# A change to a kernel

A Trainium2 kernel in raw Bass. Each change is traced through the code before it is run; then its result is given, and at the end why.

## The inputs

From the reference program:

~~~python
kernel_name = 'mk_seq_postln_d1_jaxref_r8_047b36'
_drawn_inputs = setup_inputs
def setup_inputs(seed: int=0):
    np.random.seed(seed)
    _w = jnp.asarray
    def _L0_attn_setup():
        import jax, jax.numpy as jnp
        import numpy as np
        B, T, C = (4, 256, 128)
        NH = 16
        HS = C // NH
        key = jax.random.key(seed)
        k1, k2, k3, k4, k5 = jax.random.split(key, 5)
        s_in = 1.0 / np.sqrt(C)
        x = jax.random.normal(k1, (B, T, C), dtype=jnp.float32)
        w_attn = jax.random.normal(k2, (C, 3 * C), dtype=jnp.float32) * s_in
        b_attn = jnp.zeros((3 * C,), dtype=jnp.float32)
        w_proj = jax.random.normal(k3, (C, C), dtype=jnp.float32) * s_in
        b_proj = jnp.zeros((C,), dtype=jnp.float32)
        return {'x': x, 'w_attn': w_attn, 'b_attn': b_attn, 'w_proj': w_proj, 'b_proj': b_proj}
    _L0_attn_in = _L0_attn_setup()
    def _L0_ffn_setup():
        import jax, jax.numpy as jnp
        import numpy as np
        DIM = 128
        def _reference_tuple_inner(x, W_r, W_k, W_v, mu_r, mu_k):
            B, T, C = x.shape
            x_prev = jnp.concatenate([jnp.zeros((B, 1, C), x.dtype), x[:, :-1, :]], axis=1)
            xr = mu_r * x + (1.0 - mu_r) * x_prev
            xk = mu_k * x + (1.0 - mu_k) * x_prev
            r = jax.nn.sigmoid(jnp.einsum('btc,dc->btd', xr, W_r))
            k = jnp.einsum('btc,dc->btd', xk, W_k)
            k_act = jnp.square(jax.nn.relu(k))
            out = r * jnp.einsum('btc,dc->btd', k_act, W_v)
            new_state = x[:, -1, :]
            return (out, new_state)
        key = jax.random.key(seed)
        ks = jax.random.split(key, 6)
        B, T, C = (8, 256, DIM)
        x = jax.random.normal(ks[0], (B, T, C), dtype=jnp.float32)
        s = 1.0 / np.sqrt(C)
        W_r = jax.random.uniform(ks[1], (C, C), jnp.float32, -s, s)
        W_k = jax.random.uniform(ks[2], (C, C), jnp.float32, -s, s)
        W_v = jax.random.uniform(ks[3], (C, C), jnp.float32, -s, s)
        mu_r = jax.random.uniform(ks[4], (C,), jnp.float32)
        mu_k = jax.random.uniform(ks[5], (C,), jnp.float32)
        return {'x': x, 'W_r': W_r, 'W_k': W_k, 'W_v': W_v, 'mu_r': mu_r, 'mu_k': mu_k}
    _L0_ffn_in = _L0_ffn_setup()
    _d = {'L0_attn_x': _L0_attn_in['x'], 'L0_attn_w_attn': _L0_attn_in['w_attn'], 'L0_attn_b_attn': _L0_attn_in['b_attn'], 'L0_attn_w_proj': _L0_attn_in['w_proj'], 'L0_attn_b_proj': _L0_attn_in['b_proj'], 'L0_ffn_W_r': _L0_ffn_in['W_r'], 'L0_ffn_W_k': _L0_ffn_in['W_k'], 'L0_ffn_W_v': _L0_ffn_in['W_v'], 'L0_ffn_mu_r': _L0_ffn_in['mu_r'], 'L0_ffn_mu_k': _L0_ffn_in['mu_k']}
    _x0 = _d['L0_attn_x']
    _d['L0_attn_x'] = jax.random.normal(jax.random.fold_in(jax.random.key(seed), 1), (8, 512, 128), dtype=_x0.dtype)
    del _x0
    return _d
def setup_inputs(seed=0):
    import zlib
    import numpy as np
    out = dict(_drawn_inputs(seed))
    spreads = {'L0_attn_b_attn': (0.0, 0.1), 'L0_attn_b_proj': (0.0, 0.1)}
    factors = {'L0_ffn_W_r': 3.02, 'L0_ffn_mu_r': 6.064}
    for name, (base, spread) in spreads.items():
        noise = np.random.default_rng([zlib.crc32(name.encode()), seed]).standard_normal(out[name].shape)
        drawn = base * np.exp(spread * noise) if base else spread * noise
        out[name] = jnp.asarray(drawn.astype(out[name].dtype))
    for name, factor in factors.items():
        out[name] = (out[name] * factor).astype(out[name].dtype)
    return out
~~~

## The kernel

This version passes the check below. Parts that the changes do not touch are left out, as marked.

~~~python
from contextlib import ExitStack
import concourse.bass as bass
from concourse import mybir
F32 = mybir.dt.float32
BF16 = mybir.dt.bfloat16
U32 = mybir.dt.uint32
ALU = mybir.AluOpType
ACT = mybir.ActivationFunctionType
P = 128
NB, T, C = 8, 512, 128
NH = 16
HD = C // NH
NT = T // P
HG = 4
SLOTS = NH // HG
SCALE = float(HD) ** -0.5
EPS = 1e-5
LOWEST = -3.4e38
# ... lines 19 to 51 stand in the diff
SHARED_BANK = dict.fromkeys("maxT0 xT q Y1 maxT1 proj v maxT2 Y0 kT maxT3 kv wT".split(), 0) | \
    dict.fromkeys("k ynT x1T r bp".split(), 1)
def shared_uses():
    n, at = [0, 0], {}
    for name in HEAD_ORDER:
        n[SHARED_BANK[name]] += 1
        at[-1, name] = n[SHARED_BANK[name]]
    for b in range(NB):
        for name in SHARED_ORDER:
            prev_missing = b == 0 and name in ("Y1", "ynT", "proj", "x1T", "kT", "r", "kv")
            next_missing = b == NB - 1 and name in ("xT", "q", "k", "v", "maxT3")
# ... lines 63 to 67 left out
        at[NB, name] = n[SHARED_BANK[name]]
    return at
SHARED_USES = shared_uses()
LOOP_FROM, LOOP_TO = 2, 6
def shared_use(name, b):
    if isinstance(b, int):
        return SHARED_USES[b, name]
    first = SHARED_USES[LOOP_FROM, name]
    per = SHARED_USES[LOOP_FROM + 1, name] - first
    return (b - LOOP_FROM) * per + first
def wait(eng, sem, value):
    if not isinstance(value, int) or value > 0:
        eng.wait_ge(sem, value)
def wait_apart(eng, sem, value, passed):
    wait(eng, sem, value)
    if not isinstance(value, int):
        eng.sem_inc(passed, 1)
def block_kernel(nc, x, w_attn, b_attn, w_proj, b_proj, W_r, W_k, W_v, mu_r, mu_k, out):
    with ExitStack() as ctx:
        def sb(name, shape, dt=F32):
            return ctx.enter_context(nc.sbuf_tensor(name, shape, dt))
# ... lines 89 to 91 left out
        ident_b = sb("ident_b", [P, P], BF16)
        mask_wide = sb("mask_wide", [P, T])
        neg_one = sb("neg_one", [2 * NH, T], BF16)
        zero_b = sb("zero_b", [2 * NH, T], BF16)
        w_in = sb("w_in", [P, 3 * C])
# ... lines 97 to 100 left out
        w_ffnT = sb("w_ffnT", [P, 3, C])
        b_q = sb("b_q", [P, 1])
        b_k = sb("b_k", [P, 1])
        b_v = sb("b_v", [P, 1])
        b_v_wide = sb("b_v_wide", [P, P])
        b_o = sb("b_o", [P, C])
        b_out = sb("b_out", [P, C])
        mu = [sb(f"mu{i}", [P, 1]) for i in range(2)]
        mu_rest = [sb(f"mu_rest{i}", [P, 1]) for i in range(2)]
        exponent = sb("exponent", [P, NT])
        x_in = [sb(f"x_in{i}", [P, NT, C]) for i in range(2)]
        x_res = [sb(f"x_res{i}", [P, NT, C]) for i in range(2)]
        xT = sb("xT", [P, T])
        q_part = sb("q_part", [P, 3, T], BF16)
# ... lines 115 to 122 stand in the diff
        h1 = sb("h1", [P, NT, C])
        x1 = sb("x1", [P, NT, C])
        mix_cur = [sb(f"mix_cur{i}", [P, T]) for i in range(2)]
        mix_prev = [sb(f"mix_prev{i}", [P, T]) for i in range(2)]
        mixT = [sb(f"mixT{i}", [P, T]) for i in range(2)]
        gate = sb("gate", [P, NT, C])
        relu = sb("relu", [P, T])
        kact = sb("kact", [P, T])
        gated = sb("gated", [P, NT, C])
        h2 = sb("h2", [P, NT, C])
        o_sb = sb("o_sb", [P, NT, C])
        stats = [sb(f"stats{i}", [P, NT, 6]) for i in range(2)]
        mv = [sb(f"mv{i}", [P, NT, 2]) for i in range(2)]
        var_eps = [sb(f"var_eps{i}", [P, NT]) for i in range(2)]
        rstd = [sb(f"rstd{i}", [P, NT]) for i in range(2)]
# ... lines 138 to 145 stand in the diff
        rden = sb("rden", [P, NT, HG, 2])
        def bank_of(name):
            return ctx.enter_context(nc.psum_tensor(name, [P, T], F32))
        mx_ps = [bank_of(f"mx_ps{i}") for i in range(MX_BANKS)]
        ex_ps = [bank_of(f"ex_ps{i}") for i in range(EX_BANKS)]
        pv_ps = bank_of("pv_ps")
        sh_ps = [bank_of(f"sh_ps{i}") for i in range(2)]
        w_in_loaded, w_loaded = sem("w_in_loaded"), sem("w_loaded")
        b_qk_loaded, vecs_loaded = sem("b_qk_loaded"), sem("vecs_loaded")
# ... lines 155 to 158 left out
        consts_v = sem("consts_v")
        ones_stacked = [sem(f"ones_stacked{i}") for i in range(2)]
        q_stacked, k_stacked = sem("q_stacked"), sem("k_stacked")
        rows_stacked = sem("rows_stacked")
        mx_full, mx_read = sem("mx_full"), sem("mx_read")
        ex_full, exp_done = sem("ex_full"), sem("exp_done")
        m_hi, m_parts = sem("m_hi"), sem("m_parts")
        causal = sem("causal")
# ... lines 167 to 170 left out
        mid = [sem("q_mid"), sem("k_mid")]
# ... lines 172 to 188 left out
        passed_v, passed_g, passed_s = sem("passed_v"), sem("passed_g"), sem("passed_s")
# ... lines 190 to 220 left out
        ynT_ps = x1T_ps = kv_ps = [mx_ps[0], ex_ps[0]]
        proj_ps = kT_ps = [mx_ps[1], ex_ps[1]]
        r_ps = [mx_ps[2], pv_ps]
        HALF = T // 2
        half_tiles = lambda half: range(half * NT // 2, (half + 1) * NT // 2)
        half_cols = lambda half: slice(half * HALF, (half + 1) * HALF)
        in_bank = lambda t: slice(t * P % HALF, t * P % HALF + P)
        block = ctx.enter_context(nc.Block())
        @block.sync
        def _(sp):
            def stack(which, part, b, par):
# ... lines 232 to 257 stand in the diff
            sp.dma_start(b_v[:, :], b_attn[2 * C:3 * C].rearrange("(p a) -> p a", a=1)).then_inc(vecs_loaded, 16)
            sp.dma_start(b_o[:, :], b_proj.partition_broadcast(P)).then_inc(vecs_loaded, 16)
# ... lines 260 to 273 stand in the diff
                for g in range(SLOTS):
                    if g == 0:
                        if not fixed(b) or b >= 2:
                            wait_read(sp, "proj", b - 1)
                        sp.dma_start(x_res[par][:, :, :], x_d[b]).then_inc(xres_loaded[par], 16)
                    if exists(b, g + 1):
                        if g < SLOTS - 1:
# ... lines 281 to 283 left out
                    if g == 0 and has_next(b):
                        for part in range(2):
                            for which in range(2):
                                stack(which, part, b + 1, 1 - par)
# ... lines 288 to 292 left out
                    if g == 3 and (not fixed(b) or b + 2 < NB):
                        wait_read(sp, "xT", b - 1)
                        sp.dma_start(x_in[par][:, :, :], x_d[b + 2]).then_inc(xin_loaded[par], 16)
            over_sequences(sp, body)
            store(NB - 2)
            for half in range(2):
                tiles = half_tiles(half)
                sp.wait_ge(o_done, (NB - 1) * NT + tiles.stop)
                sp.dma_start(out_d[NB - 1][:, tiles.start:tiles.stop, :], o_sb[:, tiles.start:tiles.stop, :]
                             ).then_inc(stored, 16)
            sp.wait_ge(stored, 16 * (NB + 1))
        @block.tensor
        def _(pe):
            mm = pe.matmul
# ... lines 307 to 310 left out
            def transpose4(name, b, src):
                ps, full = bank(name, b)
                for t in range(NT):
                    last = pe.transpose(ps[:, t * P:(t + 1) * P], src(t), ident[:, :])
                last.then_inc(full, 1)
            def product4(name, b, lhs, rhs):
                ps, full = bank(name, b)
                for t in range(NT):
                    last = mm(ps[:, t * P:(t + 1) * P], lhs[:, t * P:(t + 1) * P], rhs, start=True, stop=True)
                last.then_inc(full, 1)
            def product(name, b, lhs, rhs):
                ps, full = bank(name, b)
                mm(ps[:, :], lhs, rhs, start=True, stop=True).then_inc(full, 1)
            def x_transposed(step_b, b, par):
                wait(pe, xin_loaded[par], (b // 2 + 1) * 16 if fixed(b) else (b - par) * 8 + 16)
                transpose4("xT", step_b, lambda t: x_in[par][:, t, :])
            def queries(step_b):
                wait_read(pe, "xT", step_b)
                product("q", step_b, w_q[:, :], xT[:, :])
            def keys(step_b):
                product("k", step_b, w_k[:, :], xT[:, :])
            def values(step_b):
                product4("v", step_b, xT, w_in[:, 2 * C:3 * C])
            def maxima(b, par, g, u):
# ... lines 335 to 345 stand in the diff
            def logits(b, par, g, u):
                if u == 0:
                    wait(pe, rows_stacked, b * (SLOTS * 16) + (g * 16 + 16))
                (ps, before), at = ex_bank(b, g, u), 0
# ... lines 350 to 358 stand in the diff
            def max_transposed(name, step_b, b, g):
# ... lines 360 to 370 stand in the diff
                    wait_read(pe, "v", b - 1)
# ... lines 372 to 380 stand in the diff
                transpose4(name, step_b, lambda t: yT[:, t * P:(t + 1) * P])
            def attention_transposed(step_b):
                wait_read(pe, "Y1", step_b)
                transpose4("ynT", step_b, lambda t: yn[:, t, :])
            def project(step_b):
                wait_read(pe, "ynT", step_b)
                product4("proj", step_b, ynT, w_o[:, :])
            def x1_transposed(step_b, b):
                wait(pe, x1_done, b * NT + NT)
                transpose4("x1T", step_b, lambda t: x1[:, t, :])
            def ffn_in(step_b, b):
                wait(pe, mixed, b * 2 + 1)
                product("kT", step_b, w_ffnT[:, 1, :], mixT[1][:, :])
# ... lines 394 to 401 left out
            pe.wait_ge(consts_v, 3)
# ... lines 403 to 406 left out
            ps, full = bank("wT", -1)
            for w in range(3):
                last = pe.transpose(ps[:, w * P:(w + 1) * P], w_ffn[:, w, :], ident[:, :])
            last.then_inc(full, 1)
            pe.wait_ge(consts_v, 5)
            ps, full = bank("bp", -1)
            mm(ps[:, 0:C], b_v_wide[:, :], w_o[:, :], start=True, stop=True).then_inc(full, 1)
            pe.wait_ge(consts_g, 7)
            pe.wait_ge(ones_stacked[0], 16)
            for u in range(MX_UNITS):
                maxima(0, 0, 0, u)
            for u in range(MX_UNITS):
                maxima(0, 0, 1, u)
                if u == 3:
                    max_transposed("maxT3", -1, 0, 0)
            pe.wait_ge(ones_stacked[1], 16)
# ... lines 423 to 430 stand in the diff
                            else:
# ... lines 432 to 440 stand in the diff
                        if at == PE_AT["Y0"]:
                            back_to_rows("Y0", b, b, 0)
                        if has_next(b):
                            if at == PE_AT["xT"]:
                                x_transposed(b, b + 1, 1 - par)
                            if at == PE_AT["q"]:
                                queries(b)
                            if at == PE_AT["k"]:
                                keys(b)
                            if at == PE_AT["v"]:
                                values(b)
                        if has_prev(b):
                            if at == PE_AT["Y1"]:
                                back_to_rows("Y1", b, b - 1, 1)
                            if at == PE_AT["ynT"]:
                                attention_transposed(b)
                            if at == PE_AT["proj"]:
                                project(b)
                            if at == PE_AT["x1T"]:
                                x1_transposed(b, b - 1)
                            if at == PE_AT["kT"]:
                                ffn_in(b, b - 1)
                            if at == PE_AT["r"]:
                                ffn_gate(b, b - 1)
                            if at == PE_AT["kv"]:
# ... lines 466 to 472 stand in the diff
                pe.wait_ge(yn_half, half + 1)
                for t in half_tiles(half):
                    last = pe.transpose(ynT_ps[half][:, in_bank(t)], yn[:, t, :], ident[:, :])
                last.then_inc(ynT_half, 1)
            for half in range(2):
                pe.wait_ge(ynT_copied, half + 1)
                for t in half_tiles(half):
                    last = mm(proj_ps[half][:, in_bank(t)], ynT[:, t * P:(t + 1) * P], w_o[:, :], start=True, stop=True)
                last.then_inc(proj_half, 1)
            for half in range(2):
                pe.wait_ge(x1_done, last_b * NT + half_tiles(half).stop)
                for t in half_tiles(half):
                    last = pe.transpose(x1T_ps[half][:, in_bank(t)], x1[:, t, :], ident[:, :])
                last.then_inc(x1T_half, 1)
            for half in range(2):
# ... lines 488 to 492 left out
                for t in half_tiles(half):
                    last = mm(r_ps[half][:, in_bank(t)], mixT[0][:, t * P:(t + 1) * P], w_ffnT[:, 0, :],
                              start=True, stop=True)
                last.then_inc(r_half, 1)
            for half in range(2):
                pe.wait_ge(kact_half, half + 1)
                for t in half_tiles(half):
                    last = mm(kv_ps[half][:, in_bank(t)], kact[:, t * P:(t + 1) * P], w_ffnT[:, 2, :],
                              start=True, stop=True)
                last.then_inc(kv_half, 1)
        @block.scalar
        def _(act):
            def copy(name, b, dst, cols=T):
                ps, read = wait_full(act, name, b)
                act.activation(dst, ps[0:dst.shape[0], 0:cols], ACT.Copy).then_inc(read, 1)
            def exps(b, g, u):
                if u == 0:
# ... lines 510 to 516 stand in the diff
                else:
                    dst = probs[g % 2][:, h, PCOL[t]:PCOL[t] + T]
                act.activation(dst, src, ACT.Exp, scale=SCALE).then_inc(exp_done, 1)
            def max_rows(name, step_b, n):
                wait(act, rows_stacked, n * 16)
                copy(name, step_b, m_rows[:, :])
            def sums(b, j):
                wait(act, pv_done, b * SLOTS + (2 * j + 2))
                if j == 1:
                    wait_full(act, "Y0", b)
                elif has_prev(b):
                    wait_full(act, "Y1", b)
                act.activation(yT[:, :], pv_ps[:, :], ACT.Copy).then_inc(yT_done, 1)
            q_and_k = (("q", q_part, q_rest, b_q), ("k", k_part, k_rest, b_k))
            def highs(i, step_b, b):
                name, part, _, bias = q_and_k[i]
                wait(act, (q_stacked, k_stacked)[i], b * (Q_DMAS, K_DMAS)[i])
                ps, _ = wait_full(act, name, step_b)
                act.activation(part[:, 0, :], ps[:, :], ACT.Identity, bias=bias[:, 0:1]).then_inc(high[i], 1)
            def mids(i, step_b, b):
                name, part, rest, _ = q_and_k[i]
                wait_read(act, name, step_b)
                act.activation(part[:, 1, :], rest[:, :], ACT.Copy).then_inc(mid[i], 1)
            def values(step_b, b, par):
                wait(act, pv_done, b * SLOTS - SLOTS)
                ps, read = wait_full(act, "v", step_b)
                dst = vals[par][:, :, :, :].rearrange("p t (i s) w -> p (t i) s w", s=2)
                src = ps[:, :].rearrange("p (i s d) -> p i s d", s=2, d=HD)
                for s in range(2):
                    last = act.activation(dst[:, :, s, s * HD:(s + 1) * HD], src[:, :, s, :], ACT.Copy)
                last.then_inc(read, 1)
            def share(i, step_b, b):
                wait(act, mixed, b * 2)
                ps, read = wait_full(act, "x1T", step_b)
# ... lines 551 to 553 left out
                else:
                    act.activation(mix_prev[m][:, 1:T], ps[:, 0:T - 1], ACT.Copy, scale=mu_rest[m][:, 0:1]
                                   ).then_inc(key_shares if i == 1 else read, 1)
            def ffn_normed(b, tiles):
                wait(act, stored, b * 16)
                wait(act, shift_ready, b + 1)
                for t in tiles:
                    act.activation(o_sb[:, t, :], h2[:, t, :], ACT.Identity, scale=rstd[1][:, t:t + 1],
                                   bias=shift[:, t:t + 1]).then_inc(o_done, 1)
            def rectify(step_b):
                ps, read = wait_full(act, "kT", step_b)
                act.activation(relu[:, :], ps[:, :], ACT.Relu).then_inc(read, 1)
            def gates(step_b):
                ps, read = wait_full(act, "r", step_b)
# ... lines 568 to 574 stand in the diff
            mids(1, -1, 0)
            act.wait_ge(consts_g, 10)
            values(-1, 0, 0)
            copy("wT", -1, w_ffnT[:, :, :].rearrange("p w c -> p (w c)"), 3 * C)
            max_rows("maxT3", -1, 0)
            act.wait_ge(consts_g, 14)
            act.wait_ge(consts_v, 7)
# ... lines 582 to 589 stand in the diff
                        if not fixed(b) or b >= 2:
                            if at == ACT_AT["norm2"]:
                                ffn_normed(b - 2, (0, 1))
                            if at == ACT_AT["norm2b"]:
                                ffn_normed(b - 2, (2, 3))
                        if at == ACT_AT["sums0"]:
                            sums(b, 0)
                        if at == ACT_AT["sums1"] and has_prev(b):
                            sums(b - 1, 1)
                        if has_next(b):
                            if at == ACT_AT["xT"]:
                                copy("xT", b, xT[:, :])
                            for i, name in enumerate(("q", "k")):
# ... lines 603 to 622 left out
            for half in range(2):
                cols = half_cols(half)
                act.wait_ge(ynT_half, half + 1)
                act.activation(ynT[:, cols], ynT_ps[half][:, 0:HALF], ACT.Copy).then_inc(ynT_copied, 1)
            for half in range(2):
                first, n = (1, HALF) if half == 0 else (HALF + 1, HALF - 1)
                act.wait_ge(x1T_half, half + 1)
                for i in (1, 0):
                    act.activation(mix_prev[i][:, first:first + n], x1T_ps[half][:, 0:n], ACT.Copy,
                                   scale=mu_rest[i][:, 0:1]).then_inc(prev_half, 1)
            for half in range(2):
                tiles, cols = half_tiles(half), half_cols(half)
                act.wait_ge(kT_half, half + 1)
                act.activation(relu[:, cols], kT_ps[half][:, 0:HALF], ACT.Relu).then_inc(relu_half, 1)
                act.wait_ge(r_half, half + 1)
                act.activation(gate[:, tiles.start:tiles.stop, :],
                               r_ps[half][:, 0:HALF].rearrange("p (t c) -> p t c", c=C), ACT.Tanh, scale=0.5
                               ).then_inc(gate_half, 1)
        @block.vector
        def _(dve):
# ... lines 643 to 652 stand in the diff
                last.then_inc(mx_read, 1)
            def max_parts(b, g, before, before_b):
                s, m = b * SLOTS + g, m_max[g % 2]
# ... lines 656 to 664 stand in the diff
                wait(dve, low[i], b)
                ps, read = wait_full(dve, name, step_b)
                dve.scalar_tensor_tensor(out=rest[:, :], in0=ps[:, :], scalar=bias[:, 0:1], in1=part[:, 0, :],
                                         op0=ALU.add, op1=ALU.subtract).then_inc(read, 1)
            def normalise(name, step_b, b, j):
                ps, read = wait_full(dve, name, step_b)
                y = ps[:, :].rearrange("p (t h w) -> p (t h) w", t=NT, h=HG)
                r = rden[:, :, :, :].rearrange("p t h s -> p (t h) s")
                dve.reciprocal(r, y[:, :, 2 * HD:2 * HD + 2]).then_inc(rden_done, 1)
                wait(dve, rden_done, b * PAIRS + (j + 1))
                if j == 0 and has_prev(b):
                    wait_full(dve, "ynT", step_b)
                dst = yn[:, :, :].rearrange("p t (h g d) -> p (t h) g d", h=HG, d=HD)[:, :, 2 * j:2 * j + 2, :]
                dve.tensor_tensor(dst, y[:, :, 0:2 * HD].rearrange("p i (s d) -> p i s d", s=2),
                                  r.unsqueeze(3).to_broadcast([P, NT * HG, 2, HD]), ALU.mult).then_inc(read, 1)
# ... lines 680 to 687 left out
            def normed(i, b, src, dst, done, tiles):
                wait(dve, rstd_ready[i], b + 1)
                for t in tiles:
                    dve.tensor_scalar(dst[:, t, :], src[:, t, :], mv[i][:, t, 0:1], rstd[i][:, t:t + 1],
                                      ALU.subtract, ALU.mult).then_inc(done, 1)
            def attention_added(step_b, b, par):
                wait(dve, xres_ready, b + 1)
                wait(dve, x1_done, b * NT)
                ps, read = wait_full(dve, "proj", step_b)
                dve.tensor_tensor(h1[:, :, :], ps[:, :].rearrange("p (t c) -> p t c", t=NT), x_res[par][:, :, :],
                                  ALU.add).then_inc(read, 1)
            def attention_statistics(step_b, b, tiles=range(NT)):
                wait_read(dve, "proj", step_b)
# ... lines 701 to 706 left out
            def ffn_gated(step_b, b):
                wait(dve, o_done, b * NT)
                ps, read = wait_full(dve, "kv", step_b)
                wait_read(dve, "r", step_b)
                dve.scalar_tensor_tensor(out=gated[:, :, :], in0=gate[:, :, :], scalar=1.0,
                                         in1=ps[:, :].rearrange("p (t c) -> p t c", t=NT),
                                         op0=ALU.add, op1=ALU.mult).then_inc(read, 1)
            def ffn_added(step_b, b):
                wait_read(dve, "kv", step_b)
                dve.scalar_tensor_tensor(out=h2[:, :, :], in0=gated[:, :, :], scalar=0.5, in1=x1[:, :, :],
                                         op0=ALU.mult, op1=ALU.add).then_inc(h2_done, 1)
            def ffn_statistics(b, tiles=range(NT)):
                wait(dve, h2_done, b + 1)
# ... lines 720 to 736 stand in the diff
                dve.wait_ge(mid[i], 1)
                dve.tensor_tensor(part[:, 2, :], rest[:, :], part[:, 1, :], ALU.subtract).then_inc(low[i], 1)
            dve.memset(q_st[1][:, :, :].bitcast(U32), 0).then_inc(consts_v, 1)
            ps, read = wait_full(dve, "bp", -1)
            dve.tensor_tensor(b_out[:, :], ps[:, 0:C], b_o[:, :], ALU.add).then_inc(read, 1)
            dve.wait_ge(mask_ready, 2)
            for g in range(2):
                for u in range(MX_UNITS):
                    reduce_maxima(0, g, u)
                max_parts(0, g, "maxT3" if g else None, -1)
            def body(b, par):
                for g in range(SLOTS):
                    for step in range(STEPS):
# ... lines 750 to 795 left out
            y_ps, _ = wait_full(dve, "Y1", NB)
            y = y_ps[:, :].rearrange("p (t h w) -> p (t h) w", t=NT, h=HG)
            rec = rden[:, :, :, :].rearrange("p t h s -> p (t h) s")
            dve.reciprocal(rec, y[:, :, 2 * HD:2 * HD + 2]).then_inc(rden_done, 1)
            dve.wait_ge(rden_done, NB * PAIRS)
            for half in range(2):
                part = slice(half * NT * HG // 2, (half + 1) * NT * HG // 2)
# ... lines 803 to 806 left out
            def sum_statistics(i, half, total, total_done):
                tiles = half_tiles(half)
# ... lines 809 to 811 left out
                dve.wait_ge(bn[i], last_b * NT + tiles.stop)
                for t in tiles:
                    dve.bn_aggr(mv[i][:, t, :], stats[i][:, t, :]).then_inc(mean_var[i], 1)
            def half_normed(i, half, total, dst, done):
                dve.wait_ge(rstd_ready[i], last_b + half + 1)
                for t in half_tiles(half):
                    dve.tensor_scalar(dst[:, t, :], total[:, t, :], mv[i][:, t, 0:1], rstd[i][:, t:t + 1],
                                      ALU.subtract, ALU.mult).then_inc(done, 1)
            dve.wait_ge(xres_ready, NB)
            for half in range(2):
                tiles = half_tiles(half)
                dve.wait_ge(proj_half, half + 1)
                dve.tensor_tensor(h1[:, tiles.start:tiles.stop, :],
                                  proj_ps[half][:, 0:HALF].rearrange("p (t c) -> p t c", c=C),
                                  x_res[last_b % 2][:, tiles.start:tiles.stop, :], ALU.add).then_inc(h1_half, 1)
# ... lines 827 to 840 left out
            for half in range(2):
                tiles = half_tiles(half)
                here = slice(tiles.start, tiles.stop)
                dve.wait_ge(kv_half, half + 1)
                dve.wait_ge(gate_half, half + 1)
                dve.scalar_tensor_tensor(out=gated[:, here, :], in0=gate[:, here, :], scalar=1.0,
                                         in1=kv_ps[half][:, 0:HALF].rearrange("p (t c) -> p t c", c=C),
                                         op0=ALU.add, op1=ALU.mult).then_inc(gated_half, 1)
                dve.wait_ge(gated_half, half + 1)
                dve.scalar_tensor_tensor(out=h2[:, here, :], in0=gated[:, here, :], scalar=0.5, in1=x1[:, here, :],
                                         op0=ALU.mult, op1=ALU.add).then_inc(h2_half, 1)
                sum_statistics(1, half, h2, h2_half)
            dve.wait_ge(stored, 16 * last_b)
            for half in range(2):
# ... lines 855 to 866 stand in the diff
                pool.tensor_tensor(part[:, 2, :], rest[:, :], part[:, 1, :], ALU.subtract).then_inc(low[i], 1)
            def residual_biased(b, par):
                wait(pool, xres_loaded[par], (b // 2 + 1) * 16 if fixed(b) else (b - par) * 8 + 16)
                pool.tensor_tensor(x_res[par][:, :, :], x_res[par][:, :, :],
                                   b_out[:, :].unsqueeze(1).to_broadcast([P, NT, C]), ALU.add).then_inc(xres_ready, 1)
            def deviations(i, b):
                wait(pool, mean_var[i], b * NT + NT)
                wait_apart(pool, (x1_done, o_done)[i], b * NT, passed_g)
# ... lines 875 to 883 left out
            def mix(i, step_b, b):
                if i == 1:
                    wait(pool, key_shares, b + 1)
                else:
                    wait_read(pool, "x1T", step_b)
                if has_prev(b):
                    wait_full(pool, ("r", "kT")[i], step_b - 1)
                pool.tensor_tensor(mixT[i][:, :], mix_cur[i][:, :], mix_prev[i][:, :], ALU.add).then_inc(mixed, 1)
            def ones_column(par):
                dst = vals[par][:, :, :, :].rearrange("p t (i s) w -> p (t i) s w", s=2)
                for s in range(2):
                    pool.memset(dst[:, :, s, 2 * HD + s:2 * HD + s + 1], 1.0).then_inc(consts_g, 1)
            def squares(step_b):
                wait_read(pool, "kT", step_b)
# ... lines 898 to 900 left out
            pool.affine_select(out=ident[:, :], in_=ident[:, :], compare_op=ALU.not_equal, fill=1.0, base=0,
                               pattern=[[-1, P]], channel_multiplier=1).then_inc(consts_g, 1)
            pool.memset(neg_one[:, :], -1.0).then_inc(consts_g, 1)
            pool.memset(zero_b[:, :], 0.0).then_inc(consts_g, 1)
            pool.memset(k_st[0][:, :, :].bitcast(U32), 0).then_inc(consts_g, 1)
            pool.memset(ident_b[:, :], 0.0).then_inc(consts_g, 1)
            pool.wait_ge(consts_g, 6)
            pool.affine_select(out=ident_b[:, :], in_=ident_b[:, :], compare_op=ALU.not_equal, fill=1.0, base=0,
                               pattern=[[-1, P]], channel_multiplier=1).then_inc(consts_g, 1)
            pool.memset(mask_wide[:, :], 0.0).then_inc(mask_ready, 1)
            pool.wait_ge(mask_ready, 1)
            pool.affine_select(out=mask_wide[:, T - P:T], in_=mask_wide[:, T - P:T], compare_op=ALU.is_ge,
                               fill=MASKED, base=0, pattern=[[-1, P]], channel_multiplier=1).then_inc(mask_ready, 1)
# ... lines 914 to 916 left out
            pool.memset(k_st[1][:, :, :].bitcast(U32), 0).then_inc(consts_g, 1)
# ... lines 918 to 938 left out
                    if at == POOL_AT["mix1"]:
                        mix(1, b, b - 1)
                    if at == POOL_AT["mix0"]:
                        mix(0, b, b - 1)
                    if at == POOL_AT["squares"]:
                        squares(b)
# ... lines 945 to 953 stand in the diff
            deviations(1, last_b - 1)
            for i in range(2):
                for half in range(2):
                    tiles = half_tiles(half)
                    here = slice(tiles.start, tiles.stop)
                    pool.wait_ge(mean_var[i], last_b * NT + tiles.stop)
# ... lines 960 to 977 left out
    shape = inputs["L0_attn_x"].shape
# ... lines 979 to 982 left out
~~~

## The check

Each version is built for the chip and then run in the instruction-level simulator with its race detector on. The run must end, and the outputs must be finite and agree with the reference within bounds. A version can fail by a data race, a semaphore race, a deadlock, NaN or inf, wrong values, a read of memory that it has not written, or a refusal by the build. The simulator fills memory that was never written with NaN and refuses most reads of bytes that still belong to an earlier tile.

## Change 1, to the kernel above

~~~diff
--- before.py
+++ after.py
@@ -19,33 +19,44 @@
 MASKED = -1e30
 Q_PARTS = (0, 0, 0, 1, 1, 2)
 K_PARTS = (0, 1, 2, 0, 1, 0)
-MAX_ROW = len(Q_PARTS) * HD
+BANDS = 8
+MAX_BAND, MAX_STEP = len(Q_PARTS), 32
 PAIRS = SLOTS // 2
+SIDES = 2
+STACKED = NH // SIDES
 VW = 32
 PCOL = (0, 512, 1024, 896)
 PW = 1280
-EX_PAIR = ([(0, 1), (0, 3)], [(1, 0)], [(0, 0)], [(0, 2), (1, 2)], [(1, 1), (1, 3)])
-MX_PAIR = ([(0, 2)], [(0, 3)], [(1, 3)], [(0, 0), (1, 0)], [(1, 2)], [(0, 1), (1, 1)])
-EX_FILLS = [[(2 * p + h, t) for h, t in fill] for p in range(HG // 2) for fill in EX_PAIR]
-MX_FILLS = [[(2 * p + h, t) for h, t in fill] for p in range(HG // 2) for fill in MX_PAIR]
+def fills(whole, halves, shared, first):
+    sides = (first, 1 - first)
+    return [(s, [(2 * s + p, t) for t in tiles]) for tiles in (whole, halves) for p in range(HG // 2) for s in sides] + \
+        [(s, [(2 * s + p, shared) for p in range(HG // 2)]) for s in sides]
+EX_FILLS = fills((0,), (1, 3), 2, 0)
+MX_FILLS = fills((3,), (2, 0), 1, 1)
 EX_UNITS, MX_UNITS = len(EX_FILLS), len(MX_FILLS)
+ZERO_AFTER = ((0, 4), (1, 8), (3, 8), (2, 10))
+PV_ORDER = [t for t, _ in ZERO_AFTER]
 STEPS = MX_UNITS
-NO_EX = (7, 8)
-EX_AT = {step: u for u, step in enumerate(s for s in range(STEPS) if s not in NO_EX)}
-PV_AT = {1: 0, 3: 1, 7: 2, 9: 3}
-PE_AT = {"maxT0": 2, "xT": 4, "q": 7, "k": 10, "Y1": 12, "maxT1": 16, "ynT": 17, "proj": 20, "v": 23, "maxT2": 26,
-         "x1T": 30, "Y0": 35, "kT": 38, "maxT3": 41, "r": 42, "kv": 44}
-ACT_AT = {"maxT0": 2, "xT": 4, "q": 6, "sums1": 9, "k": 11, "q_mid": 12, "k_mid": 15, "maxT1": 16, "ynT": 16, "norm2":
-          20, "norm2b": 23, "v": 25, "maxT2": 26, "share0": 31, "share1": 32, "sums0": 33, "share2": 36, "share3": 37,
-          "kT": 38, "maxT3": 40, "r": 41}
-DVE_AT = {"aggregates2": 0, "q": 10, "Y1": 11, "k": 12, "add1": 20, "stats1": 22, "stats1b": 22, "aggregates1": 23,
-          "norm1b": 26, "norm1": 27, "Y0": 35, "gated": 44, "add2": 46, "stats2": 47, "stats2b": 47}
+PV_AT = {1: 0, 3: 1, 6: 2, 8: 3}
+PE_AT = {"maxT0": 2, "xT": 3, "q": 6, "k": 8, "Y1": 10, "maxT1": 13, "ynT": 14, "proj": 16, "v": 19, "maxT2": 22,
+         "x1T": 25, "Y0": 29, "kT": 32, "maxT3": 34, "r": 35, "kv": 37}
+ACT_AT = {"maxT0": 2, "xT": 3, "q": 5, "sums1": 8, "k": 9, "q_mid": 10, "k_mid": 13, "maxT1": 13, "ynT": 13, "norm2":
+          16, "norm2b": 19, "v": 21, "maxT2": 22, "share0": 26, "share1": 27, "sums0": 28, "share2": 30, "share3": 31,
+          "kT": 32, "maxT3": 33, "r": 34}
+DVE_AT = {"aggregates2": 0, "q": 8, "Y1": 9, "k": 10, "add1": 16, "stats1": 18, "stats1b": 18, "aggregates1": 19,
+          "norm1b": 22, "norm1": 23, "Y0": 29, "gated": 37, "add2": 38, "stats2": 39, "stats2b": 39}
 POOL_AT = {"deviations2": 0, "residual": 1, "q_low": 2, "k_low": 3, "deviations1": 6, "mix1": 7, "mix0": 9, "squares":
            9}
 MX_BANKS = 3
+MX_BANK = (0, 1, 2, 0, 1, 2, 0, 1, 2, 1)
 EX_BANKS = 2
 def head_of(g, h):
     return h * SLOTS + g
+def mx_age(u):
+    return next(n for n in range(1, MX_UNITS) if MX_BANK[(u - n) % MX_UNITS] == MX_BANK[u])
+def side_of(g, h):
+    s, p = divmod(h, HG // 2)
+    return slice(s * P // SIDES, (s + 1) * P // SIDES), p * SLOTS + g
 SHARED_ORDER = sorted(PE_AT, key=PE_AT.get)
 HEAD_ORDER = "xT q k v wT bp maxT3".split()
 TAIL_ORDER = ["Y1"]
@@ -115,8 +126,8 @@
         k_part = sb("k_part", [P, 3, T], BF16)
         q_rest = sb("q_rest", [P, T])
         k_rest = sb("k_rest", [P, T])
-        q_st = [sb(f"q_st{i}", [P, NH, T], BF16) for i in range(2)]
-        k_st = [sb(f"k_st{i}", [P, NH, T], BF16) for i in range(2)]
+        q_st = [sb(f"q_st{i}", [P, STACKED, T], BF16) for i in range(2)]
+        k_st = [sb(f"k_st{i}", [P, STACKED, T], BF16) for i in range(2)]
         vals = [sb(f"vals{i}", [P, NT, NH, VW]) for i in range(2)]
         yn = sb("yn", [P, NT, C])
         ynT = sb("ynT", [P, T])
@@ -138,8 +149,8 @@
         neg_mean = sb("neg_mean", [P, NT])
         shift = sb("shift", [P, NT])
         m_max = [sb(f"m_max{i}", [P, NT, HG]) for i in range(2)]
-        masked = [sb(f"masked{i}", [P, T]) for i in range(len(MX_PAIR))]
-        m_part = sb("m_part", [P, NT, 2, HG], BF16)
+        masked = [sb(f"masked{i}", [P, T]) for i in range(6)]
+        m_part = sb("m_part", [P, NT, SIDES, 2, HG // 2], BF16)
         m_rows = sb("m_rows", [2 * HG, T], BF16)
         probs = [sb(f"probs{i}", [P, HG, PW]) for i in range(2)]
         yT = sb("yT", [P, T])
@@ -232,26 +243,26 @@
                 if part == 0:
                     wait_apart(sp, exp_done, (b - 1) * (SLOTS * EX_UNITS), passed_s)
                 if which == 0 and part == 0:
-                    sp.dma_start(q_st[par][MAX_ROW:MAX_ROW + 2, :, :], zero_b[:, :]).then_inc(q_stacked, 16)
+                    sp.dma_start(q_st[par][MAX_BAND::MAX_STEP, :, :], zero_b[:, :]).then_inc(q_stacked, 16)
                 st, part_of, sem_of = ((q_st[par], q_part, q_stacked), (k_st[par], k_part, k_stacked))[which]
                 wait(sp, (high, mid, low)[part][which], b + 1)
                 for band, band_part in enumerate((Q_PARTS, K_PARTS)[which]):
                     if band_part == part:
-                        sp.dma_start(st[band * HD:(band + 1) * HD, :, :], part_of[:, part, :]).then_inc(sem_of, 16)
+                        sp.dma_start(st[band::BANDS, :, :], part_of[:, part, :]).then_inc(sem_of, 16)
             def stack_maxima(b, par, g, step_b, name):
                 wait_read(sp, name, step_b)
-                first = head_of(g, 0)
-                sp.dma_start(q_st[par][MAX_ROW:MAX_ROW + 2, first::SLOTS, :],
+                sp.dma_start(q_st[par][MAX_BAND::MAX_STEP, g::SLOTS, :],
                              m_rows[:, :]).then_inc(rows_stacked, 16)
             def store(b):
                 wait(sp, o_done, b * NT + NT)
                 sp.dma_start(out_d[b], o_sb[:, :, :]).then_inc(stored, 16)
             sp.dma_start(x_in[0][:, :, :], x_d[0]).then_inc(xin_loaded[0], 16)
             sp.dma_start(w_in[:, :], w_attn).then_inc(w_in_loaded, 16)
-            sp.dma_start(b_q[:, :], b_attn[0:C].rearrange("(h d a) -> d h a", d=HD, a=1),
-                         allow_slow_non_contiguous=True).then_inc(b_qk_loaded, 16)
-            sp.dma_start(b_k[:, :], b_attn[C:2 * C].rearrange("(h d a) -> d h a", d=HD, a=1),
-                         allow_slow_non_contiguous=True).then_inc(b_qk_loaded, 16)
+            for i, bias in enumerate((b_q, b_k)):
+                for side in range(SIDES):
+                    half = slice(side * P // SIDES, (side + 1) * P // SIDES)
+                    sp.dma_start(bias[half, :], b_attn[i * C:(i + 1) * C][half].rearrange("(j d a) -> d j a", d=HD, a=1),
+                                 allow_slow_non_contiguous=True).then_inc(b_qk_loaded, 16)
             for w, wd in enumerate((W_r, W_k, W_v)):
                 sp.dma_start(w_ffn[:, w, :], wd).then_inc(w_loaded, 16)
             sp.dma_start(w_o[:, :], w_proj).then_inc(w_loaded, 16)
@@ -260,14 +271,14 @@
             for i, m in enumerate((mu_r, mu_k)):
                 sp.dma_start(mu[i][:, :], m.rearrange("(p a) -> p a", a=1)).then_inc(vecs_loaded, 16)
             sp.wait_ge(consts_g, 5)
-            sp.dma_start(k_st[0][MAX_ROW:MAX_ROW + 2, :, :], neg_one[:, :]).then_inc(ones_stacked[0], 16)
+            sp.dma_start(k_st[0][MAX_BAND::MAX_STEP, :, :], neg_one[:, :]).then_inc(ones_stacked[0], 16)
             sp.wait_ge(consts_v, 4)
             for part in range(3):
                 for which in range(2):
                     stack(which, part, 0, 0)
             sp.dma_start(x_in[1][:, :, :], x_d[1]).then_inc(xin_loaded[1], 16)
             sp.wait_ge(consts_g, 11)
-            sp.dma_start(k_st[1][MAX_ROW:MAX_ROW + 2, :, :], neg_one[:, :]).then_inc(ones_stacked[1], 16)
+            sp.dma_start(k_st[1][MAX_BAND::MAX_STEP, :, :], neg_one[:, :]).then_inc(ones_stacked[1], 16)
             sp.wait_ge(consts_v, 8)
             stack_maxima(0, 0, 0, -1, "maxT3")
             def body(b, par):
@@ -335,11 +346,11 @@
                 if g == 0 and u == 0:
                     wait(pe, q_stacked, b * Q_DMAS + Q_DMAS)
                     wait(pe, k_stacked, b * K_DMAS + K_DMAS)
-                wait(pe, mx_read, b * (SLOTS * MX_UNITS) + (g * MX_UNITS + u - MX_BANKS + 1))
-                ps, at = mx_ps[u % MX_BANKS], 0
-                for h, t in MX_FILLS[u]:
-                    n, hd = (t + 1) * P, head_of(g, h)
-                    last = mm(ps[:, at:at + n], q_st[par][:, hd, t * P:(t + 1) * P], k_st[par][:, hd, 0:n],
+                wait(pe, mx_read, b * (SLOTS * MX_UNITS) + (g * MX_UNITS + u - mx_age(u) + 1))
+                ps, at = mx_ps[MX_BANK[u]], 0
+                for h, t in MX_FILLS[u][1]:
+                    n, (side, slot) = (t + 1) * P, side_of(g, h)
+                    last = mm(ps[:, at:at + n], q_st[par][side, slot, t * P:(t + 1) * P], k_st[par][side, slot, 0:n],
                               start=True, stop=True)
                     at += n
                 last.then_inc(mx_full, 1)
@@ -350,9 +361,9 @@
                 wait(pe, exp_done, b * (SLOTS * EX_UNITS) + (g * EX_UNITS + u - before + 1))
                 if ps in mx_ps:
                     wait(pe, mx_read, NB * SLOTS * MX_UNITS)
-                for h, t in EX_FILLS[u]:
-                    n, hd = T - t * P, head_of(g, h)
-                    last = mm(ps[:, at:at + n], k_st[par][:, hd, t * P:(t + 1) * P], q_st[par][:, hd, t * P:T],
+                for h, t in EX_FILLS[u][1]:
+                    n, (side, slot) = T - t * P, side_of(g, h)
+                    last = mm(ps[:, at:at + n], k_st[par][side, slot, t * P:(t + 1) * P], q_st[par][side, slot, t * P:T],
                               start=True, stop=True)
                     at += n
                 last.then_inc(ex_full, 1)
@@ -360,11 +371,11 @@
                 wait(pe, m_parts, b * SLOTS + (g + 1))
                 ps, full = bank(name, step_b)
                 for t in range(NT):
-                    last = mm(ps[0:2 * HG, t * P:(t + 1) * P], m_part[:, t, :, :], ident_b[:, :],
+                    last = mm(ps[0:2 * HG, t * P:(t + 1) * P], m_part[:, t, :, :, :], ident_b[:, :],
                               start=True, stop=True)
                 last.then_inc(full, 1)
             def weighted_values(b, par, g, t):
-                wait(pe, causal, b * (SLOTS * 2 * NT) + (g * 2 * NT + NT + t + 1))
+                wait(pe, causal, b * (SLOTS * NT) + (g * NT + PV_ORDER.index(t) + 1))
                 if t == 0 and g % 2 == 0:
                     wait(pe, yT_done, b * PAIRS + g // 2)
                 if t == 0 and g == 0:
@@ -372,9 +383,9 @@
                 for h in range(HG):
                     last = mm(pv_ps[h * VW:(h + 1) * VW, t * P:T], vals[par][:, t, head_of(g, h), :],
                               probs[g % 2][:, h, PCOL[t]:PCOL[t] + T - t * P],
-                              start=(t == 0 and g % 2 == 0), stop=(t == NT - 1 and g % 2 == 1),
+                              start=(t == 0 and g % 2 == 0), stop=(t == PV_ORDER[-1] and g % 2 == 1),
                               skip_group_check=True)
-                if t == NT - 1:
+                if t == PV_ORDER[-1]:
                     last.then_inc(pv_done, 1)
             def back_to_rows(name, step_b, b, j):
                 wait(pe, yT_done, b * PAIRS + (j + 1))
@@ -423,8 +434,7 @@
             def body(b, par):
                 for g in range(SLOTS):
                     for step in range(STEPS):
-                        if step in EX_AT:
-                            logits(b, par, g, EX_AT[step])
+                        logits(b, par, g, step)
                         if exists(b, g + 2):
                             if g < 2:
                                 maxima(b, par, g + 2, step)
@@ -432,9 +442,9 @@
                                 maxima(b + 1, 1 - par, g - 2, step)
                         if step in PV_AT and exists(b, g - 1):
                             if g:
-                                weighted_values(b, par, g - 1, PV_AT[step])
+                                weighted_values(b, par, g - 1, PV_ORDER[PV_AT[step]])
                             else:
-                                weighted_values(b - 1, 1 - par, SLOTS - 1, PV_AT[step])
+                                weighted_values(b - 1, 1 - par, SLOTS - 1, PV_ORDER[PV_AT[step]])
                         at = g * STEPS + step
                         if at == PE_AT[f"maxT{g}"] and exists(b, g + 1):
                             max_transposed(f"maxT{g}", b, b, g + 1)
@@ -466,7 +476,7 @@
                                 ffn_out(b, b - 1)
             over_sequences(pe, body)
             last_b = NB - 1
-            for t in range(NT):
+            for t in PV_ORDER:
                 weighted_values(last_b, last_b % 2, SLOTS - 1, t)
             back_to_rows("Y1", NB, last_b, 1)
             for half in range(2):
@@ -510,7 +520,7 @@
                     wait(act, pv_done, b * SLOTS + (g - 1))
                 wait(act, ex_full, b * (SLOTS * EX_UNITS) + (g * EX_UNITS + u + 1))
                 src = ex_bank(b, g, u)[0][:, :]
-                (h, t), *more = EX_FILLS[u]
+                (h, t), *more = EX_FILLS[u][1]
                 if (h + 1, t) in more:
                     src = src.rearrange("p (h q) -> p h q", h=2)
                     dst = probs[g % 2][:, h:h + 2, PCOL[t]:PCOL[t] + T - t * P]
@@ -568,7 +578,7 @@
                 act.activation(gate[:, :, :], ps[:, :].rearrange("p (t c) -> p t c", t=NT), ACT.Tanh, scale=0.5
                                ).then_inc(read, 1)
             copy("xT", -1, xT[:, :])
-            act.wait_ge(b_qk_loaded, 32)
+            act.wait_ge(b_qk_loaded, 64)
             highs(0, -1, 0)
             highs(1, -1, 0)
             mids(0, -1, 0)
@@ -582,8 +592,7 @@
             def body(b, par):
                 for g in range(SLOTS):
                     for step in range(STEPS):
-                        if step in EX_AT:
-                            exps(b, g, EX_AT[step])
+                        exps(b, g, step)
                         at = g * STEPS + step
                         if at == ACT_AT[f"maxT{g}"] and exists(b, g + 1):
                             max_rows(f"maxT{g}", b, b * SLOTS + (g + 1))
@@ -643,10 +652,10 @@
             def reduce_maxima(b, g, u):
                 wait_apart(dve, mx_full, b * (SLOTS * MX_UNITS) + (g * MX_UNITS + u + 1), passed_v)
                 at = 0
-                for h, t in MX_FILLS[u]:
+                for h, t in MX_FILLS[u][1]:
                     n = (t + 1) * P
                     last = dve.tensor_tensor_reduce(
-                        out=masked[u % len(MX_PAIR)][:, at:at + n], in0=mx_ps[u % MX_BANKS][:, at:at + n],
+                        out=masked[u % len(masked)][:, at:at + n], in0=mx_ps[MX_BANK[u]][:, at:at + n],
                         in1=mask_wide[:, T - n:T], op0=ALU.add, op1=ALU.max, scale=1.0, scalar=LOWEST,
                         accum_out=m_max[g % 2][:, t, h:h + 1])
                     at += n
@@ -656,9 +665,10 @@
                 wait(dve, mx_read, b * (SLOTS * MX_UNITS) + (g + 1) * MX_UNITS)
                 if before:
                     wait_full(dve, before, before_b)
-                dve.tensor_copy(m_part[:, :, 0, :], m[:, :, :]).then_inc(m_hi, 1)
+                sides = m[:, :, :].rearrange("p t (s i) -> p t s i", s=SIDES)
+                dve.tensor_copy(m_part[:, :, :, 0, :], sides).then_inc(m_hi, 1)
                 wait(dve, m_hi, s + 1)
-                dve.tensor_tensor(m_part[:, :, 1, :], m[:, :, :], m_part[:, :, 0, :], ALU.subtract).then_inc(m_parts, 1)
+                dve.tensor_tensor(m_part[:, :, :, 1, :], sides, m_part[:, :, :, 0, :], ALU.subtract).then_inc(m_parts, 1)
             def rests(i, step_b, b):
                 name, part, rest, bias = (("q", q_part, q_rest, b_q), ("k", k_part, k_rest, b_k))[i]
                 wait(dve, high[i], b + 1)
@@ -720,17 +730,17 @@
                 statistics(1, b, h2, tiles)
             def ffn_aggregates(b):
                 aggregates(1, b)
-            dve.memset(q_st[0][:, 0:NH // 2, :].bitcast(U32), 0).then_inc(consts_v, 1)
+            dve.memset(q_st[0][:, 0:STACKED // 2, :].bitcast(U32), 0).then_inc(consts_v, 1)
             dve.wait_ge(w_in_loaded, 16)
             for i, w in enumerate((w_q, w_k)):
-                dve.tensor_copy(w[:, :].rearrange("p (d h) -> p d h", d=HD),
-                                w_in[:, i * C:(i + 1) * C].rearrange("p (h d) -> p d h", d=HD)).then_inc(consts_v, 1)
-            dve.memset(q_st[0][:, NH // 2:NH, :].bitcast(U32), 0).then_inc(consts_v, 1)
+                dve.tensor_copy(w[:, :].rearrange("p (s d j) -> p s d j", s=SIDES, d=HD),
+                                w_in[:, i * C:(i + 1) * C].rearrange("p (s j d) -> p s d j", s=SIDES, d=HD)).then_inc(consts_v, 1)
+            dve.memset(q_st[0][:, STACKED // 2:STACKED, :].bitcast(U32), 0).then_inc(consts_v, 1)
             dve.wait_ge(vecs_loaded, 64)
             dve.tensor_copy(b_v_wide[:, :], b_v[:, 0:1].to_broadcast([P, P])).then_inc(consts_v, 1)
             for i in range(2):
                 dve.tensor_scalar(mu_rest[i][:, :], mu[i][:, :], -1.0, 1.0, ALU.mult, ALU.add).then_inc(consts_v, 1)
-            dve.wait_ge(b_qk_loaded, 32)
+            dve.wait_ge(b_qk_loaded, 64)
             rests(0, -1, 0)
             rests(1, -1, 0)
             for i, (part, rest) in enumerate(((q_part, q_rest), (k_part, k_rest))):
@@ -855,12 +865,12 @@
                 half_normed(1, half, h2, o_sb, o_done)
         @block.gpsimd
         def _(pool):
-            def zero_behind(b, g, pair):
-                wait_apart(pool, exp_done, b * (SLOTS * EX_UNITS) + (g * EX_UNITS + 5 * pair + 5), passed_g)
-                for t in range(NT):
-                    blocks = probs[g % 2][:, 2 * pair:2 * pair + 2, PCOL[t]:PCOL[t] + P]
-                    pool.affine_select(out=blocks, in_=blocks, compare_op=ALU.is_ge, fill=0.0, base=0,
-                                       pattern=[[0, 2], [1, P]], channel_multiplier=-1).then_inc(causal, 1)
+            def zero_behind(b, g, t):
+                after = dict(ZERO_AFTER)[t]
+                wait_apart(pool, exp_done, b * (SLOTS * EX_UNITS) + (g * EX_UNITS + after), passed_g)
+                blocks = probs[g % 2][:, :, PCOL[t]:PCOL[t] + P]
+                pool.affine_select(out=blocks, in_=blocks, compare_op=ALU.is_ge, fill=0.0, base=0,
+                                   pattern=[[0, HG], [1, P]], channel_multiplier=-1).then_inc(causal, 1)
             def lows(i, b):
                 part, rest = ((q_part, q_rest), (k_part, k_rest))[i]
                 wait(pool, mid[i], b + 1)
@@ -945,9 +955,10 @@
             def body(b, par):
                 for g in range(SLOTS):
                     others(b, par, 3 * g)
-                    zero_behind(b, g, 0)
+                    zero_behind(b, g, PV_ORDER[0])
                     others(b, par, 3 * g + 1)
-                    zero_behind(b, g, 1)
+                    for t in PV_ORDER[1:]:
+                        zero_behind(b, g, t)
                     others(b, par, 3 * g + 2)
             over_sequences(pool, body)
             last_b = NB - 1
~~~

### Trace

1. Hunks in order.
 - Constants: heads move from 50-row stacks in 16 slots to two 64-partition sides in 8 slots. `EX_FILLS`/`MX_FILLS` become (side, tiles), `STEPS` goes from 12 to 10, and the values of `PV_AT`, `PE_AT`, `ACT_AT` and `DVE_AT`, and `MX_BANK`, `mx_age`, `side_of` and `ZERO_AFTER`, are new.
 - `q_st`/`k_st` shapes halve; `masked` stays six buffers; `m_part` becomes [P, NT, 2, 2, 2].
 - Sync: band, zero, minus-one and maxima DMAs use strided partitions; four bias DMAs replace two.
 - Tensor: `maxima`, `logits`, the maxima transpose and `weighted_values` use the new indices, order and counts.
 - Scalar: the `exps` source list, the `b_qk_loaded` count, one unit per step.
 - Vector: `reduce_maxima` banks, `max_parts`, zeroing and weight copies, the bias wait.
 - GpSimd: `zero_behind` works per t instead of per head pair.

2. Does the stacked layout match the weights? The weight copy sends column (s j d) to (s d j), so q channel s*64+d*8+j is head s*8+j, dimension d. The bias DMA fills partition s*64+d*8+j from `"(j d a) -> d j a"` of the same half, which agrees. `st[band::BANDS, :, :]` is 16 partitions × 8 slots × 512 = 128 × 512 elements; destination k = s*8+d, slot j reads source partition 8k+j = s*64+d*8+j. The data lands on partition s*64+d*8+band, slot j. `side_of(g,h)` gives s = h//2, slot (h%2)*4+g, so the head is 8s+4(h%2)+g = 4h+g = `head_of`. Consistent.

3. Maxima rows: `6::32` is partitions 6, 38, 70, 102, two per side, all band 6, which no data band (0..5) touches. `zero_b` and `neg_one` have 32 rows = 4 × 8. `m_rows` has 8 rows in the order (side, high/low, i) from `m_part[:, t, :, :, :]`; the destination order is (partition, slots g and g+4), meaning side, high/low, i. This matches `"p t (s i) -> p t s i"` with h = 2s+i. Bands 6 and 7 elsewhere are zeroed by the memsets; `0:STACKED//2` and the other half cover 8 slots, and `consts_v` still rises once each, so `wait_ge(consts_v, 4)` holds. Every one of the 64 contracted rows is written.

4. Are the strided operands legal? The partition step is in dim 0 of a DMA. The Trainium skill's DMA page takes the partition from dim 0 and warns only of later dims stepping partitions; here later dims are slots and columns. Matmul operands are contiguous `slice(0,64)` or `slice(64,128)`, starts which the skill's TensorE page admits, with both operands on the same rows. `m_part[:, :, :, 0, :]` has three free dims, of which t (step 8) and s (step 4) merge.

5. Fills. `EX_FILLS`: t=0 for heads 0,2,1,3; then (1,3) for 0,2,1,3; then t=2 for the pairs (0,1) and (2,3). Widths are 512, 384+128 and 256+256. `MX_FILLS`: t=3 (512) for heads 2,0,3,1; (2,0) 384+128; shared t=1 256+256. All 16 (h,t) are covered, ten units each, each fill filling a bank. In `exps`, (h,1),(h,3) writes columns 512..1023, which are `PCOL` 512 and 896; the t=2 pair takes the h:h+2 branch.

6. Can two row tiles write one bank at once? The skill's PSUM page makes that a collision. A fill has one side only. The neighbouring logits and maxima in a step use `ex_ps` and `mx_ps`, different banks. Reuse of a maxima bank is gated: `mx_age` for u=0..9 is 4,2,4,3,3,3,3,3,3,2. For u=0 the wait is for previous unit 6 (bank 0), for u=1 previous unit 9 (bank 1), for u=9 unit 7. Each wait covers the exact previous user's read, hence its matmuls. For the logits, `exp_done` against `before` does the same; `ex_bank` is left out, but `EX_UNITS` was 10 and stays 10.

7. `masked[u % 6]` with ten units: unit 6 writes `masked[0]` and the next group's unit 0 writes it again, four units later. Is that write-after-write ordered? Unit 0 waits `mx_full`, whose matmul waited the read of unit 6. Unit 1 (`masked[1]`, previously unit 7) follows a wait on unit 9; unit 2 (`masked[2]`, previously unit 8) one on unit 8; unit 3 one on the new unit 0. Slots 4 and 5 are farther back. Ordered.

8. Causal zeroing. `ZERO_AFTER` waits 4, 8, 8, 10 exps: t=0 is complete after four, t=1 and t=3 after eight, t=2 after ten. GpSimd increments `causal` four times a group in the order 0,1,3,2; `weighted_values` waits b*16+g*4+index+1. First: 1; b=0 g=3 t=2: 16; last: 128. The start flag stays on t=0, the first issued and full width 0:T; `pv_done` fires on t=2, the last. Probabilities are overwritten only after `pv_done` through g-2, which already follows the zeroing.

9. Bias semaphore: four DMAs of 16 give 64, and both consumers wait 64. No partial count is used.

10. Could the new steps deadlock? The shared-bank order from `PE_AT` is unchanged: maxT0, xT, q, k, Y1, maxT1, ynT, proj, v, maxT2, x1T, Y0, kT, maxT3, r, kv.
 - Scalar q at 5 waits the product at tensor step 6; logits 6 need only exp 4, already done.
 - Scalar sums1 at 8 needs the fourth PV at step 8, after logits 8, which need exp 6; its zeroing belongs to the previous sequence.
 - Vector Y1 at 9 waits tensor step 10; that step's logits need exp 8 (issued before sums1) and its maxima u=0 unit 6.
 - Scalar ynT at 13 against tensor 14, maxT3 33 against 34 and r 34 against 35 need exps only up to their own step.

11. GpSimd placement: mix1 sits at slot 7, before zeroing t=1 of g=2, which the tensor engine needs at 33. mix1 needs the key shares (scalar 27), from x1T at 25, from norm1 at 23, from deviations1 at slot 6 and aggregates1 at 19. Squares at slot 9 needs kT at 32, and kT needs mix1. The g=3 zeroing behind it is needed only at 41. k_low at slot 3 waits k_mid at 13, before zeroing g=1, needed at 21. No cycle.

12. Prologue: `maxT3` at g=1, u==3 waits `m_parts` 1, produced before the vector engine starts g=1; its second `max_parts` waits the transpose already issued. Unit 3 needs g=1 unit 0 read, which follows the first `max_parts`. Consistent. The vector body with its `max_parts` placement is left out.

13. Weighing: no fault was met. The riskiest new access is the reuse of `masked` and maxima banks across the ten-unit boundary, closed by `g * MX_UNITS + u - mx_age(u) + 1`. The forecast is a pass; the remaining doubt is the unprinted `ex_bank` and vector body.

Verdict before the run: it passes the check (chance of passing: 85 in 100).

### Result

The version passed the check. It also gave the right result on a Trainium2 chip.

## Why change 1 passed

A near version failed with a data race:

~~~text
PsumBankConflict: PSUM bank conflict (core 0): PE WRITE(mx_ps0) and the earlier DVE READ(mx_ps0) both use PSUM bank 0, partitions 0-31, and nothing orders them: the earlier instruction is DVE instruction #44 and engine PE is only synchronized with DVE instructions through #37.
[cut]
~~~

From that version to this one:

~~~diff
--- before.py
+++ after.py
@@ -49,7 +49,10 @@
            9}
 MX_BANKS = 3
+MX_BANK = (0, 1, 2, 0, 1, 2, 0, 1, 2, 1)
 EX_BANKS = 2
 def head_of(g, h):
     return h * SLOTS + g
+def mx_age(u):
+    return next(n for n in range(1, MX_UNITS) if MX_BANK[(u - n) % MX_UNITS] == MX_BANK[u])
 def side_of(g, h):
     s, p = divmod(h, HG // 2)
@@ -344,6 +347,6 @@
                     wait(pe, q_stacked, b * Q_DMAS + Q_DMAS)
                     wait(pe, k_stacked, b * K_DMAS + K_DMAS)
-                wait(pe, mx_read, b * (SLOTS * MX_UNITS) + (g * MX_UNITS + u - MX_BANKS + 1))
-                ps, at = mx_ps[u % MX_BANKS], 0
+                wait(pe, mx_read, b * (SLOTS * MX_UNITS) + (g * MX_UNITS + u - mx_age(u) + 1))
+                ps, at = mx_ps[MX_BANK[u]], 0
                 for h, t in MX_FILLS[u][1]:
                     n, (side, slot) = (t + 1) * P, side_of(g, h)
@@ -653,5 +656,5 @@
                     n = (t + 1) * P
                     last = dve.tensor_tensor_reduce(
-                        out=masked[u % len(masked)][:, at:at + n], in0=mx_ps[u % MX_BANKS][:, at:at + n],
+                        out=masked[u % len(masked)][:, at:at + n], in0=mx_ps[MX_BANK[u]][:, at:at + n],
                         in1=mask_wide[:, T - n:T], op0=ALU.add, op1=ALU.max, scale=1.0, scalar=LOWEST,
                         accum_out=m_max[g % 2][:, t, h:h + 1])
~~~

With ten maxima units a group and three banks, the weakest place is the group boundary, where unit 0 of the next group reuses a bank.

In the near version the bank is `u % MX_BANKS`, so unit 9 and the following unit 0 both take `mx_ps[0]`. The wait `u - MX_BANKS + 1` asks at u = 0 for 10g − 2 reads, which covers units 0 to 7 of the group before. Unit 9's read is not covered. The message fits: a PE write to `mx_ps0` against an earlier DVE read of `mx_ps0` that PE is not synchronized with. That the pair is unit 0 against unit 9 is likely; the message gives only an instruction number. By the same count, units 1 and 2 were covered.

The passing version puts unit 9 in bank 1 through `MX_BANK` and derives the distance with `mx_age`. Unit 0 then follows unit 6 and waits for 10g − 3 reads (units 0 to 6). Unit 1 follows unit 9 and waits for 10g. Unit 2 follows unit 8 and waits for 10g − 1.

The rule is in the message and in the Trainium skill's PSUM page: accesses by two engines to one bank and quadrant must be ordered.

The trace in hindsight. The forecast was right. Step 6 decided it: its ages "4,2,4,3,3,3,3,3,3,2" recount exactly, and each wait reaches the read of the bank's last user. Step 7 closes the `masked` reuse on the same waits; unit 0 after unit 6 and unit 2 after unit 8 are exactly covered.

Steps 6 and 12 rested partly on left-out lines (`ex_bank` and the vector body), and step 11 on the unprinted numbering of the shares. The simulator pass settles those doubts for the checker. On the chip only a right result is reported.

To carry over. When a change alters the number of units rotating over a fixed set of PSUM banks, recompute for each unit across the wrap which unit last used its bank, and check that the wait's count includes that unit's read. A constant distance equal to the number of banks fails with `u % MX_BANKS` when, as with ten units on three banks, the count is not a multiple.
